# A change to a kernel

A Trainium2 kernel in raw Bass. Each change is traced through the code before it is run; then its result is given, and at the end why.

## The inputs

From the reference program:

~~~python
kernel_name = 'mk_adaln_d2_jaxref_r8_7abfa1'
~~~

The reference program's inputs, by name, type and shape:

~~~text
L0_attn_x: float32 [1, 1024, 256]
L0_attn_Wq: float32 [256, 256]
L0_attn_bq: float32 [256]
L0_attn_Wk: float32 [256, 256]
L0_attn_bk: float32 [256]
L0_attn_Wv: float32 [256, 256]
L0_attn_bv: float32 [256]
L0_attn_Wg: float32 [256, 256]
L0_attn_bg: float32 [256]
L0_attn_Wo: float32 [256, 256]
L0_attn_bo: float32 [256]
L0_ffn_gate_W_packed: int32 [2048, 128]
L0_ffn_gate_scales: float32 [2048, 8]
L0_ffn_up_W_packed: int32 [2048, 128]
L0_ffn_up_scales: float32 [2048, 8]
L0_ffn_down_W_packed: int32 [256, 1024]
L0_ffn_down_scales: float32 [256, 64]
L0_c: float32 [1, 256]
L0_wmod: float32 [256, 1536]
L1_attn_Wq: float32 [256, 256]
L1_attn_bq: float32 [256]
L1_attn_Wk: float32 [256, 256]
L1_attn_bk: float32 [256]
L1_attn_Wv: float32 [256, 256]
L1_attn_bv: float32 [256]
L1_attn_Wo: float32 [256, 256]
L1_attn_bo: float32 [256]
L1_ffn_ln1_w: float32 [256]
L1_ffn_ln2_w: float32 [256]
L1_ffn_Wq: float32 [256, 256]
L1_ffn_Wk: float32 [256, 256]
L1_ffn_Wv: float32 [256, 256]
L1_ffn_Wo: float32 [256, 256]
L1_ffn_A: float32 [256, 16]
L1_ffn_B: float32 [16, 1024]
L1_ffn_W_in_base: float32 [1024, 256]
L1_ffn_W_up_base: float32 [1024, 256]
L1_ffn_W_down: float32 [256, 1024]
L1_c: float32 [1, 256]
L1_wmod: float32 [256, 1536]
~~~

## The kernel

This version passes the check below. Parts that the changes do not touch are left out, as marked.

~~~python
from contextlib import ExitStack
import numpy as np
import concourse.bass as bass
from concourse import mybir
ALU = mybir.AluOpType
ACT = mybir.ActivationFunctionType
AX = mybir.AxisListType.X
F32 = mybir.dt.float32
F32R = mybir.dt.float32r
BF16 = mybir.dt.bfloat16
I32 = mybir.dt.int32
U16 = mybir.dt.uint16
P = 128
T = 1024
# ... lines 15 to 18 left out
KC = D // P
HALF = 512
NH = T // HALF
CHUNK = 64
F0, F1 = 2048, 1024
FC = (F0 // P, F1 // P)
FC_BASE = (0, F0 // P)
# ... lines 26 to 31 left out
def p1_banks():
    banks = []
    for blk, (g, c) in enumerate(BLOCKS):
        for ch in range(c + 1):
            for qt in range(4 * c, 4 * c + 4):
                w = min(HALF, (qt + 1) * P - ch * HALF)
                k = HALF // w
# ... lines 39 to 42 left out
BANKS_END = [max(i for i, x in enumerate(BANKS) if x[0] == blk) + 1 for blk in range(len(BLOCKS))]
STEPS = [(blk, g, c, kt) for blk, (g, c) in enumerate(BLOCKS) for kt in range(4 * c + 4)]
STEPS_END = [max(i for i, x in enumerate(STEPS) if x[0] == blk) + 1 for blk in range(len(BLOCKS))]
FULL = [blk for blk, (g, c) in enumerate(BLOCKS) if c == 1]
SPARE = len(STEPS) - 12
def p2_cols(c, kt):
    q0 = max(kt * P, c * HALF)
    return q0, (c + 1) * HALF - q0
# ... lines 51 to 55 left out
def attention_order(l):
# ... lines 57 to 75 left out
    def ready_score():
        if scores == 2 * len(STEPS):
            return None
        i, half = divmod(scores, 2)
# ... lines 80 to 93 left out
    while values < len(STEPS) or maxima or outs:
# ... lines 95 to 134 left out
        elif what == "score":
            i, half = divmod(scores, 2)
# ... lines 137 to 144 left out
        else:
# ... lines 146 to 151 left out
            if values == STEPS_END[blk]:
                order.append(("copy", blk))
# ... lines 154 to 159 left out
def build(nc, a, out):
    ctx = ExitStack()
    with ctx:
# ... lines 163 to 179 left out
        hT = sb("hT", [P, KC, T])
# ... lines 181 to 186 left out
        attT = (hT, hT, attT2)
        woT = [sb(f"woT{i}", [P, KC, D]) for i in range(2)]
        (wmod0, raw0), (wmod1,), (scale,), (parts, vp), (b_hi, m_hi) = overlay(
            [("wmod0", [P, KC, 1536], F32), ("raw0", [P, 5, KC, D], F32)],
            [("wmod1", [P, KC, 1536], F32)],
            [("scale", [P, 4, 6 * P], F32)],
# ... lines 193 to 195 left out
        ((wf_hi, wf_lo, gl, it, it_hi, it_lo, packed, wd, nib, sgn, dbl, r16), (v1, g, qT, km, _, _, cum), (_, nat),
         (qr, kr)) = overlay(
            [("wf_hi", [P, 2, 6 * P], F32R), ("wf_lo", [P, 2, 6 * P], F32R), ("gl", [P, 2, HALF], F32),
             ("it", [P, 2, HALF], F32), ("it_hi", [P, 2, HALF], F32R), ("it_lo", [P, 2, HALF], F32R),
# ... lines 200 to 205 left out
            [("qr", [P, NH, H, HALF], BF16), ("kr", [P, NH, H, HALF], BF16)])
        nat3 = nat[:, :].rearrange("p (m x) -> p m x", m=3)
        (qk,), (pt,), (parts3,) = overlay([("qk", [P, NT, 2 * D], F32)], [("pt", [P, 4, 2, HALF], F32)],
                                          [("parts3", [P, 16, HALF], BF16)])
        late = parts3[:, 8:14, :].rearrange("p (a b) t -> p a b t", a=2)
        early = qr[:, 1, 0:6, :].rearrange("p (a b) t -> p a b t", a=2)
        def piece(l, n, half):
            if n < 2:
                return parts[:, n, :, half * HALF:(half + 1) * HALF]
            if half == 0:
                return early[:, n - 2, :, :]
            return late[:, n - 2, :, :] if l else parts2[:, n - 2, :, HALF:T]
        t1 = sb("t1", [P, 2, HALF])
        t2 = sb("t2", [P, 2, HALF])
# ... lines 220 to 231 left out
        gate = sb("gate", [P, 2, 12])
        gtmp = sb("gtmp", [P, 3, 2, 12])
        gbo = sb("gbo", [P, 2, KC])
        gate16 = sb("gate16", [P, KC])
# ... lines 236 to 243 left out
        spin = sb("spin", [P, HALF], BF16)
# ... lines 245 to 261 left out
        psum = ctx.enter_context(nc.psum_tensor("psum", [P, 8, HALF], F32))
        bank = [psum[:, i, :] for i in range(8)]
        scr = nc.dram_tensor("parts_scratch", [4, 3, P, T], BF16, kind="Internal").ap()
        names = """ld_x ld_vec ld_wmod0 ld_wmod0b ld_raw0 ld_bias ld_rope ld_packed ld_wmod1
# ... lines 266 to 272 left out
            att_t at_e wo_m ysem bt x_upd
            qt sp_h sp_r sp_m sp_l sp_p qr_ld0 qr_ld1 qr_ld2 qr_ld3 qr_ld4 qr_ld5 qr_ld6 qr_ld7 vp_e
            p1_s p1_mx m_max m_step m_t m_c m_ld0 m_ld1 s2 ex pv ob ot at_r
            u_t ss_ok ss_ve ss_sd ss_rs dg rb_m rb_ok a_f a_hi_s woa_m woa_ok ab
            z_m z_ok ha_m mm_f mm_h mm_ok bst h_f h_hi_s h_ok fs
            dq w_sc wf_h wf_l g_m u_m gl_s it_s it_h it_l fdn out_done""".split()
        names += [f"{z}w{i}" for z in "qk" for i in range(4)]
        names += [f"nat{i}" for i in range(FC[1])] + [f"ld_scale{i}" for i in range(4)]
        S = {n: sem(n) for n in names}
        def low_part(l, w):
            return (S["sp_l"], 2 * l + w + 1) if w < 2 else (S["sp_p"], 6 * l + w - 1)
        def split_bank(l, w):
            return w if l == 0 else w % 4
        def att_bank(k, half, dt):
# ... lines 287 to 292 stand in the diff
            def load(dst, src, s):
                sp.dma_start(dst, src).then_inc(S[s], 16)
            xin = a["L0_attn_x"].rearrange("o (t p) d -> p (o t) d", p=P)
            load(x[:, 0:4, :], xin[:, 0:4, :], "ld_x")
            load(x[:, 4:8, :], xin[:, 4:8, :], "ld_x")
            for i, n in enumerate(["L0_c", "L1_c"]):
                load(vrow[2 * i:2 * i + 2, :], a[n].rearrange("o (c p) -> (o c) p", p=P), "ld_vec")
            for i, n in enumerate(["L0_attn_bo", "L1_attn_bv", "L1_attn_bo", "L1_ffn_ln1_w", "L1_ffn_ln2_w"]):
                load(vrow[4 + 2 * i:6 + 2 * i, :], a[n].rearrange("(c p) -> c p", p=P), "ld_vec")
            load(brow[:, :], a["bias_rows"].rearrange("(c p) -> c p", p=P), "ld_bias")
            wm0 = a["L0_wmod"].rearrange("(c p) n -> p c n", p=P)
            load(wmod0[:, :, 0:512], wm0[:, :, 0:512], "ld_wmod0")
            for i, n in enumerate("qkvgo"):
# ... lines 306 to 316 left out
            for i, n in enumerate("qkvo"):
# ... lines 318 to 326 left out
            for i, n in enumerate("qkvo"):
                load(raw[:, i], a[f"L1_ffn_W{n}"].rearrange("(o p) k -> p o k", p=P), "ld_raw2")
            sp.wait_ge(S["mod_mm"], 3)
            for j in range(FC[0] // 2):
                if j >= 4:
                    sp.wait_ge(S["w_sc"], 2 * (j - 4) + 2)
                for m, n in enumerate(["gate", "up"]):
                    load(scale[:, j % 4, m * D:(m + 1) * D],
                         a[f"L0_ffn_{n}_scales"][:, j * D:(j + 1) * D].unsqueeze(1).to_broadcast([8, 16, D]), f"ld_scale{j % 4}")
                load(scale[:, j % 4, 2 * D:3 * D],
                     a["L0_ffn_down_scales"][8 * j:8 * j + 8, :].unsqueeze(1).to_broadcast([8, 16, D]), f"ld_scale{j % 4}")
            def parts_out(l, half, dt):
                for is_k in range(2):
                    w2 = 2 * dt + is_k
                    tok = slice(half * HALF, (half + 1) * HALF)
                    sp.wait_ge(*low_part(l, 4 * half + w2))
                    sp.dma_start(scr[w2, :, :, tok].rearrange("s p t -> p s t"), piece(l, w2, half)).then_inc(S[f"{'qk'[is_k]}w{2 * half + dt}"], 16)
            def spread(l, half, g):
                tok = slice(half * HALF, (half + 1) * HALF)
                heads = slice(4 * (g % 2), 4 * (g % 2) + 4)
                for is_k, dst in enumerate((qr, kr)):
                    sp.wait_ge(S[f"{'qk'[is_k]}w{2 * half + g // 2}"], 16 * (l + 1))
                    for first, part, n in ((0, 0, 3), (3, is_k, 2), (5, 2 * is_k, 1)):
                        src = scr[2 * (g // 2) + is_k, part:part + n].rearrange("s (d h) t -> (s d) h t", d=DH)
                        sp.dma_start(dst[DH * first:DH * (first + n), half, 4 * g:4 * g + 4, :], src[:, heads, tok]
# ... lines 352 to 382 left out
            for f in range(FC[1]):
                for m, n in enumerate(["W_in_base", "W_up_base", "W_down"]):
# ... lines 385 to 392 left out
        def _(pe):
            def mm3(dst, st_hi, st_lo, mv_hi, mv_lo, first, last):
                pe.matmul(dst, st_hi, mv_hi, start=first, stop=False)
                pe.matmul(dst, st_hi, mv_lo, start=False, stop=False)
                return pe.matmul(dst, st_lo, mv_hi, start=False, stop=last)
            def layer_norm(n):
                for u in range(4):
                    half, dt = divmod(u, 2)
# ... lines 401 to 408 left out
            def token_major(t, dst, c0, c1, b0=None):
                for kc in range(KC):
                    m = mm3(dst, h_hi[:, kc, t * P:(t + 1) * P], h_lo[:, kc, t * P:(t + 1) * P],
# ... lines 412 to 420 left out
                    pe.wait_ge(S["att_w"], 8 * k + (4 * half + 4 if k == 0 or half == 0 else 8))
                    for j in range(4):
                        m = pe.transpose(bank[att_bank(k, half, dt)][:, j * P:(j + 1) * P],
                                         att[:, 4 * half + j, dt * P:(dt + 1) * P], ident[:, :])
                    m.then_inc(S["att_t"], 1)
            def out_projection(k, u, kcs=range(KC)):
                half, dt = divmod(u, 2)
                pe.wait_ge(S["at_e"], 4 * k + 2 * half + 2)
                for kc in kcs:
                    m = pe.matmul(bank[wo_bank(k, u)][:, :], woT[k][:, kc, dt * P:(dt + 1) * P],
                                  attT[k][:, kc, half * HALF:(half + 1) * HALF],
                                  start=kc == 0, stop=kc == KC - 1)
                if kc == KC - 1:
# ... lines 434 to 440 stand in the diff
                        for dt in range(KC):
                            m = pe.transpose(bank[6 + v % 2][:, j * D + dt * P:j * D + (dt + 1) * P],
                                             y[:, dt, (2 * v + j) * P:(2 * v + j + 1) * P], ident[:, :])
                    m.then_inc(S["bt"], 1)
            def mlp_in(f, n):
                i, half = divmod(n, 2)
                N = 2 * FC_BASE[f] + n
                b = i % 2
                if half == 0:
                    pe.wait_ge(S["wf_l"], 2 * (FC_BASE[f] + i + 1))
                if N:
                    pe.wait_ge(S["gl_s"], N)
                tok = slice(half * HALF, (half + 1) * HALF)
                for kc in range(KC):
                    w = slice(kc * P, (kc + 1) * P)
                    m = mm3(bank[4][:, :], wf_hi[:, b, w], wf_lo[:, b, w], h_hi[:, kc, tok], h_lo[:, kc, tok],
                            kc == 0, kc == KC - 1 and f == 0)
                if f == 1:
                    if i == 0:
                        pe.wait_ge(S["mm_ok"], half + 1)
                    m = pe.matmul(bank[4][:, :], b_hi[0:96, i * P:(i + 1) * P], m_hi[0:96, tok],
# ... lines 462 to 468 stand in the diff
                            kc == 0, kc == KC - 1)
                m.then_inc(S["u_m"], 1)
            def mlp_down(f, n):
# ... lines 472 to 478 stand in the diff
                            it_hi[:, N % 2, :], it_lo[:, N % 2, :], i == 0, i == FC[f] - 1)
                m.then_inc(S["fdn"], 1)
            def mlp(f):
                units = 2 * FC[f]
                for n in range(units + 1):
                    if n < units:
                        mlp_in(f, n)
                    if n >= 1:
                        mlp_down(f, n - 1)
            pe.wait_ge(S["ident_ok"], 2)
            pe.wait_ge(S["ld_vec"], 16 * 7)
            pe.transpose(bank[4][:, 0:7 * KC], vrow[:, :], ident[0:7 * KC, 0:7 * KC]).then_inc(S["vec_t"], 1)
            def modulation(wmod, l, b, j):
# ... lines 492 to 529 left out
            def kv_pair(t):
# ... lines 531 to 535 left out
                for f in range(2):
                    for r in range(2):
                        rows = slice(CHUNK * r, CHUNK * (r + 1))
# ... lines 539 to 541 left out
            def out_pair(t):
# ... lines 543 to 546 left out
                for f in range(2):
                    for r in range(2):
                        c = 2 * t + r
                        rows = slice(CHUNK * r, CHUNK * (r + 1))
# ... lines 551 to 589 left out
            pe.wait_ge(S["gl_s"], 2 * FC[0])
# ... lines 591 to 625 left out
            def low_rank_out(half):
                pe.wait_ge(S["at_e"], 8 + 2 * half + 2)
                for kc in range(KC):
                    m = pe.matmul(bank[(4, 2)[half]][0:96, :], woa[:, kc, :],
                                  attT[2][:, kc, half * HALF:(half + 1) * HALF], start=kc == 0, stop=kc == KC - 1)
                m.then_inc(S["z_m"], 1)
            def low_rank_in(half):
                pe.wait_ge(S["h_ok"], 2 * half + 2)
                tok = slice(half * HALF, (half + 1) * HALF)
                for kc in range(KC):
                    m = mm3(bank[half][0:96, :], a_hi[:, kc, :], a_lo[:, kc, :], h_hi[:, kc, tok], h_lo[:, kc, tok],
                            kc == 0, kc == KC - 1)
                m.then_inc(S["ha_m"], 1)
            def attention(l):
# ... lines 640 to 656 left out
                for what, i, *at in ORDER[l]:
# ... lines 658 to 683 left out
                    elif what == "score":
# ... lines 685 to 696 left out
                        for j in range(2):
                            h = 4 * gp + 2 * at[0] + j
                            m = pe.matmul(bank[4 + 2 * at[0] + j][:, 0:w], kr[0:PARTS_ROWS + 3, kt // 4, h, (kt % 4) * P:(kt % 4 + 1) * P],
                                          qr[0:PARTS_ROWS + 3, c, h, q0 - c * HALF:HALF], start=True, stop=not is_diag(c, kt))
# ... lines 701 to 707 left out
                    elif what == "value":
# ... lines 709 to 716 left out
                        for j in range(4):
                            m = pe.matmul(bank[3][32 * j:32 * j + 32, q0 - c * HALF:q0 - c * HALF + w],
# ... lines 719 to 753 left out
            for v in range(4):
                pe.wait_ge(S["ln_f"], 12 + 2 * (v // 2) + 2)
                for j in range(2):
                    for dt in range(KC):
                        m = pe.transpose(bank[4 + v][:, j * D + dt * P:j * D + (dt + 1) * P],
                                         hT[:, dt, (2 * v + j) * P:(2 * v + j + 1) * P], ident[:, :])
# ... lines 760 to 767 left out
            for w in range(8):
# ... lines 769 to 772 left out
                tok = slice(half * HALF, (half + 1) * HALF)
                for kc in range(KC):
                    c0 = is_k * D + dt * P
                    m = mm3(bank[w % 4][:, :], w_hi[:, kc, c0:c0 + P], w_lo[:, kc, c0:c0 + P],
                            h_hi[:, kc, tok], h_lo[:, kc, tok], kc == 0, kc == KC - 1)
# ... lines 778 to 792 left out
        def _(act):
            def weight_hi(i, dst, off):
# ... lines 795 to 804 left out
                act.copy(dst[:, :, off:off + D], src).then_inc(S["wt_hi"], 1)
# ... lines 806 to 808 left out
            def layer_norm_mod(n):
                l, second = divmod(n, 2)
                act.wait_ge(S["mod_ok"], (1, 2, 3, 3)[n])
                for u in range(4):
                    half, dt = divmod(u, 2)
                    act.wait_ge(S["ln_t"], 4 * n + u + 1)
                    act.activation(hT[:, dt, half * HALF:(half + 1) * HALF], bank[u][:, :], ACT.Identity,
                                   scale=onep[:, l, 6 * second + 2 + dt:6 * second + 3 + dt],
                                   bias=mod[:, l, 6 * second + dt:6 * second + dt + 1]).then_inc(S["ln_f"], 1)
            def attention_out(k, half):
                for dt in range(KC):
                    act.wait_ge(S["att_t"], 4 * k + 2 * half + dt + 1)
                    b, dst = bank[att_bank(k, half, dt)], attT[k][:, dt, half * HALF:(half + 1) * HALF]
                    if k == 1:
                        q = act.activation(dst, b[:, :], ACT.Identity, bias=vec[:, 3, dt:dt + 1])
                    else:
                        q = act.copy(dst, b[:, :])
                    q.then_inc(S["at_e"], 1)
            def projected(k, first=0, last=4):
                act.wait_ge(S["mod_ok"], k + 2)
                for u in range(first, last):
                    half, dt = divmod(u, 2)
                    act.wait_ge(S["wo_m"], 4 * k + u + 1)
                    act.activation(y[:, dt, half * HALF:(half + 1) * HALF], bank[wo_bank(k, u)][:, :], ACT.Identity,
                                   scale=gate[:, k, 4 + dt:5 + dt], bias=gbo[:, k, dt:dt + 1]).then_inc(S["ysem"], 1)
            def v_copy(l, t, src):
# ... lines 835 to 837 left out
                act.copy(vp[:, t, :, 0:DH], src[:, 0:D].rearrange("p (h d) -> p h d", h=H)
                         ).then_inc(S["vp_e"], 1)
            def split_hi(l, w):
                half, n = divmod(w, 4)
# ... lines 842 to 846 left out
                act.copy(piece(l, n, half)[:, (0, 2)[n % 2], :], bank[split_bank(l, w)][:, :]
                         ).then_inc(S["sp_h"], 1)
            def split_middle(l, w):
                act.wait_ge(S["sp_r"], 8 * l + w + 1)
                half, n = divmod(w, 4)
                act.copy(piece(l, n, half)[:, 1, :], rest[:, w % 4, :]
# ... lines 853 to 859 left out
            def mlp_operand_hi(u):
                half, dt = divmod(u, 2)
                act.wait_ge(S["h_f"], u + 1)
                act.copy(h_hi[:, dt, half * HALF:(half + 1) * HALF], t2[:, u % 2, :]).then_inc(S["h_hi_s"], 1)
            def attention(l):
                act.activation(sd[:, 0:1], minus1[:, :], ACT.Exp)
                for what, i, *at in ORDER[l]:
                    if what == "score":
# ... lines 868 to 877 left out
                        act.activation(pt[:, n % 4, :, 0:w], psum[:, b:b + 2, 0:w], ACT.Exp, scale=0.25
# ... lines 879 to 885 left out
                    elif what == "rowmax":
# ... lines 887 to 890 left out
                        act.copy(m3T[0:48, n % 2, :], bank[at[0]][:, :].bitcast(BF16)[0:48, 0:P]
                                 ).then_inc(S["m_c"], 1)
                        if n == 0:
                            split_middle(0, 6)
                            split_middle(0, 7)
                    elif what == "max" and i in V_BEHIND[l]:
                        v_copy(l, V_BEHIND[l][i], bank[3])
                    elif what == "max" and l == 0 and i == BANKS_END[0]:
                        split_middle(0, 4)
                        split_middle(0, 5)
                    elif what == "copy":
                        n = 8 * l + i
                        act.wait_ge(S["pv"], 2 * (len(STEPS) * l + STEPS_END[i]))
                        if n >= 2:
                            act.wait_ge(S["ot"], n - 1)
                        act.copy(osb[:, n % 2, :], bank[3][:, :]).then_inc(S["ob"], 1)
# ... lines 907 to 913 stand in the diff
                else:
                    act.wait_ge(S[f"nat{i}"], 48)
                    src = nat3[:, :, i * D:(i + 1) * D]
                act.copy(wf_hi[:, i % 2, :].rearrange("p (m k) -> p m k", k=D), src).then_inc(S["wf_h"], 2)
            def low_rank_tanh(half):
                act.wait_ge(S["z_m"], half + 1)
                act.activation(t1[0:96, half, :], bank[(4, 2)[half]][0:96, :], ACT.Tanh).then_inc(S["z_ok"], 1)
            def mlp(f, func):
                units = 2 * FC[f]
                for n in range(units + 1):
                    N = 2 * FC_BASE[f] + n
# ... lines 925 to 935 stand in the diff
            act.wait_ge(S["vec_t"], 1)
            act.copy(vec[:, :, :], bank[4][:, 0:7 * KC].rearrange("p (i c) -> p i c", c=KC)).then_inc(S["vec_ok"], 1)
            act.wait_ge(S["vec_ok"], 1)
            act.activation(silc[:, :, :], vec[:, 0:2, :], ACT.Silu).then_inc(S["silu_c"], 1)
            layer_norm_std(0)
            for i in range(4):
                weight_hi(i, w_hi, i * D)
            layer_norm_mod(0)
            weight_hi(4, woT[0], 0)
            for s in range(NT + 1):
                if s < NT:
                    vg = bank[5 + 2 * (s % 2)]
                    act.wait_ge(S["vj"], s + 1)
                    act.copy(v1[:, s, :, 0:P], vg[:, 0:D].rearrange("p (f k) -> p f k", f=2)).then_inc(S["v_b"], 1)
                    act.copy(g[:, s, :], vg[:, D:2 * D]).then_inc(S["g_b"], 1)
                if s >= 1:
                    act.wait_ge(S["rp_add"], s)
                    act.activation(t2[:, (s - 1) % 2, :], qk[:, s - 1, :], ACT.Exp, bias=minus1[:, :]).then_inc(S["el_ex"], 1)
            act.wait_ge(S["g_b"], 8)
            act.activation(g[:, :, :], g[:, :, :], ACT.Sigmoid).then_inc(S["sg"], 1)
            for t in range(NT):
                if 2 <= t < 6:
                    weight_hi(t + 3, (w_hi, w_hi, w_hi, woT[1])[t - 2], (0, D, 2 * D, 0)[t - 2])
                act.wait_ge(S["q_t"], t + 1)
                act.copy(qT[:, :, t * P:(t + 1) * P], bank[t % 2][:, 0:D].rearrange("p (c k) -> p c k", c=KC)
                         ).then_inc(S["q_e"], 1)
            attention_out(0, 0)
            attention_out(0, 1)
            projected(0)
            mlp_weights_hi(0, 0)
# ... lines 966 to 976 stand in the diff
                v_copy(0, t, bank[5 + 2 * (t % 2)])
            split(0, 4)
            for t in range(4, 6):
                v_copy(0, t, bank[5 + 2 * (t % 2)])
            for w in range(4, 8):
                split_hi(0, w)
            attention(0)
            projected(1, 0, 1)
            attention_out(1, 1)
            projected(1, 1, 4)
            act.wait_ge(S["woa_m"], 1)
            act.copy(woa[:, :, :], bank[1][:, 0:192].rearrange("p (c k) -> p c k", c=KC)).then_inc(S["woa_ok"], 1)
            layer_norm_std(3)
# ... lines 990 to 998 left out
            for half in range(2):
                act.wait_ge(S["rb_m"], half + 1)
                act.copy(rb[:, half * HALF:(half + 1) * HALF], bank[4 + half][:, :]).then_inc(S["rb_ok"], 1)
            for u in range(4):
                half, dt = divmod(u, 2)
                act.wait_ge(S["a_f"], u + 1)
                act.copy(h_hi[:, dt, half * HALF:(half + 1) * HALF], t2[:, u % 2, :]).then_inc(S["a_hi_s"], 1)
            split(1, 8)
            for t in range(4):
                v_copy(1, t, bank[4 + t])
            attention(1)
            low_rank_tanh(0)
            attention_out(2, 1)
# ... lines 1012 to 1022 stand in the diff
            def weight_lo(i, off):
                dve.wait_ge(S["wt_hi"], i + 1)
                src = raw0[:, i] if i < 5 else raw[:, (i - 5) % 4]
                dve.tensor_tensor(w_lo[:, :, off:off + D], src, w_hi[:, :, off:off + D].bitcast(F32),
                                  ALU.subtract).then_inc(S["wt_lo"], 1)
            def layer_norm_stats(n, t0):
                for t in range(t0, t0 + 2):
                    if n == 0:
                        dve.wait_ge(S["ld_x"], 32)
                    else:
                        dve.wait_ge(S["x_upd"], 4 * (n - 1) + t // 2 + 1)
                    dve.bn_stats(stats[:, t, :], x[:, t, :]).then_inc(S["ln_stats"], 1)
# ... lines 1035 to 1037 left out
            def layer_norm(n):
                dve.wait_ge(S["ln_mv"], 8 * n + 8)
                dve.tensor_scalar(ve[:, :], mv[:, :, 1], 1e-5, None, ALU.add).then_inc(S["ln_ve"], 1)
# ... lines 1041 to 1043 left out
                for t in range(NT):
# ... lines 1045 to 1047 left out
                    dve.tensor_scalar(dst, src, mv[:, t, 0:1], rs[:, t:t + 1],
                                      ALU.subtract, ALU.mult).then_inc(S["ln_xn"], 1)
            def halves(n, first=0, last=4):
                for u in range(first, last + 1):
                    if u < last:
                        half, dt = divmod(u, 2)
                        dve.wait_ge(S["ln_f"], 4 * n + u + 1)
                        tok = slice(half * HALF, (half + 1) * HALF)
                        dve.tensor_copy(h_hi[:, dt, tok], hT[:, dt, tok]).then_inc(S["ln_hi"], 1)
                    if u > first:
                        half, dt = divmod(u - 1, 2)
                        dve.wait_ge(S["ln_hi"], 4 * n + u)
                        tok = slice(half * HALF, (half + 1) * HALF)
                        dve.tensor_tensor(h_lo[:, dt, tok], hT[:, dt, tok], h_hi[:, dt, tok].bitcast(F32),
                                          ALU.subtract).then_inc(S["ln_hl"], 1)
# ... lines 1063 to 1065 left out
            def modulation_first():
                modulation_copy(0, 0, 5, 0, 4)
                dve.wait_ge(S["mod_cp"], 1)
                dve.tensor_scalar(onep[:, 0, 0:4], mod[:, 0, 0:4], 1.0, None, ALU.add).then_inc(S["mod_ok"], 1)
            def modulation_rest(l):
                dve.wait_ge(S["mod_cp"], l + 2)
                dve.wait_ge(S["ln_f"], 4)
                dve.tensor_scalar(onep[:, l, :], mod[:, l, :], 1.0, None, ALU.add)
                dve.tensor_scalar(gtmp[:, 0, l, :], mod[:, l, :], 0.0, 2.0, ALU.is_ge, ALU.mult)
                dve.tensor_scalar(gtmp[:, 1, l, :], mod[:, l, :], -1.0, None, ALU.mult).then_inc(S["mod_1"], 1)
# ... lines 1076 to 1080 left out
                dve.scalar_tensor_tensor(gate[:, l, :], gtmp[:, 0, l, :], -1.0, gtmp[:, 1, l, :], ALU.add, ALU.mult
                                         ).then_inc(S["mod_2"], 1)
                dve.wait_ge(S["mod_2"], l + 1)
                if l == 0:
                    dve.tensor_scalar(gate16[:, :], gate[:, 0, 10:12], 16.0, None, ALU.mult)
                dve.wait_ge(S["vec_ok"], 1)
                dve.tensor_tensor(gbo[:, l, :], gate[:, l, 4:6], vec[:, 2 + 2 * l, :], ALU.mult
# ... lines 1088 to 1092 left out
            def rope_cos(l, t):
# ... lines 1094 to 1102 left out
                dve.tensor_tensor(z[0], z[1], c, ALU.mult).then_inc(S["rp_t1"], 1)
            def rope_sin(l, t):
                if l == 0 and t >= 2:
                    dve.wait_ge(S["el_f"], t - 1)
                for i in range(2):
# ... lines 1108 to 1113 left out
                    q = dve.tensor_tensor(z[0], z[1], s, ALU.mult)
                q.then_inc(S["rp_t2"], 1)
            def rope_add(l, t):
                dve.wait_ge(S["rp_t1"], 8 * l + t + 1)
                dve.wait_ge(S["rp_t2"], 8 * l + t + 1)
                dve.scalar_tensor_tensor(qk[:, t, :], t1[:, t % 2, :], 1.0 - l, t2[:, t % 2, :], ALU.add, ALU.add
                                         ).then_inc(S["rp_add"], 1)
            def update(r):
                dve.wait_ge(S["ln_xn"], 8 * (r + 1))
                for v in range(4):
                    dve.wait_ge(S["bt"], 4 * r + v + 1)
                    dve.tensor_tensor(x[:, 2 * v:2 * v + 2, :], bank[6 + v % 2][:, :].rearrange("p (t d) -> p t d", t=2),
                                      x[:, 2 * v:2 * v + 2, :], ALU.add).then_inc(S["x_upd"], 1)
# ... lines 1127 to 1130 left out
            def split(l, first=0, last=8):
                for w in range(first, last + 1):
                    if w < last:
                        half, n = divmod(w, 4)
# ... lines 1135 to 1137 left out
                        dve.tensor_tensor(rest[:, w % 4, :], bank[split_bank(l, w)][:, :],
                                          piece(l, n, half)[:, (0, 2)[n % 2], :], ALU.subtract
                                          ).then_inc(S["sp_r"], 1)
                    if first < w <= 2:
                        half, n = divmod(w - 1, 4)
                        dve.wait_ge(S["sp_m"], 8 * l + w)
                        dve.tensor_tensor(piece(l, n, half)[:, (2, 0)[n % 2], :], rest[:, (w - 1) % 4, :],
                                          piece(l, n, half)[:, 1, :], ALU.subtract).then_inc(S["sp_l"], 1)
            def scaled_product(u, w, f_sem, ok_sem, ok_base):
                half, dt = divmod(u, 2)
                tok = slice(half * HALF, (half + 1) * HALF)
# ... lines 1149 to 1151 left out
                dve.scalar_tensor_tensor(t2[:, u % 2, :], hT[:, dt, tok], vec[:, w, dt:dt + 1], rb[:, tok],
                                         ALU.mult, ALU.mult).then_inc(S[f_sem], 1)
            def scaled_low(u, hi_sem, ok_sem):
                half, dt = divmod(u, 2)
                tok = slice(half * HALF, (half + 1) * HALF)
                dve.wait_ge(S[hi_sem], u + 1)
                dve.tensor_tensor(h_lo[:, dt, tok], t2[:, u % 2, :], h_hi[:, dt, tok].bitcast(F32),
                                  ALU.subtract).then_inc(S[ok_sem], 1)
            def low_rank_halves():
# ... lines 1161 to 1163 left out
                dve.tensor_tensor(a_lo[:, :, :], a_rep[:, :, :], a_hi[:, :, :].bitcast(F32), ALU.subtract
# ... lines 1165 to 1171 left out
                dve.tensor_tensor(b_hi[32:64, :], b_raw[32:64, :], b_hi[32:64, :].bitcast(F32), ALU.subtract
# ... lines 1173 to 1181 left out
            def attention(l):
                for what, i, *at in ORDER[l]:
# ... lines 1184 to 1203 left out
                    elif what == "out":
# ... lines 1205 to 1212 left out
                        dve.tensor_tensor(att[:, 4 * c:4 * c + 4, 4 * gp * DH:4 * (gp + 1) * DH].rearrange(
                            "p t (h d) -> p t h d", h=4), b[:, :, :, 0:DH],
                            rd[:, :, :].unsqueeze(3).to_broadcast([P, 4, 4, DH]), ALU.mult).then_inc(S["att_w"], 1)
            def dequantise_bits(i):
                j, odd = divmod(i, 2)
                g2 = packed[:, 0:2 * F0].bitcast(U16).rearrange("p (m f k two) -> p m f k two", m=2, f=FC[0], two=2)
# ... lines 1219 to 1232 left out
                q.then_inc(S["dq"], 1)
            def dequantise_value(i):
                dve.wait_ge(S["dq"], 5 * i + 2)
                dve.tensor_scalar(nib[:, :], nib[:, :], 0x3E00, None, ALU.bitwise_or).then_inc(S["dq"], 1)
                dve.wait_ge(S["dq"], 5 * i + 3)
                dve.tensor_scalar(dbl[:, :], nib[:, :].bitcast(BF16), 2.0, -0.25, ALU.mult, ALU.add
                                  ).then_inc(S["dq"], 1)
                dve.wait_ge(S["dq"], 5 * i + 4)
                dve.tensor_tensor(dbl[:, :], dbl[:, :], nib[:, :].bitcast(BF16), ALU.min
                                  ).then_inc(S["dq"], 1)
                dve.wait_ge(S["dq"], 5 * i + 5)
                dve.tensor_tensor(nib[:, :], dbl[:, :].bitcast(U16), sgn[:, :], ALU.bitwise_or
                                  ).then_inc(S["nib_ok"], 1)
# ... lines 1246 to 1252 stand in the diff
                                  wf_hi[:, i % 2, :].bitcast(F32).rearrange("p (m k) -> p m k", k=D),
                                  ALU.subtract).then_inc(S["wf_l"], 2)
            def mlp(f):
                units = 2 * FC[f]
                for n in range(units):
                    N = 2 * FC_BASE[f] + n
# ... lines 1259 to 1265 stand in the diff
                    if f == 0 and n // 2 + 2 < FC[f]:
                        (dequantise_bits, dequantise_value)[n % 2](n // 2 + 2)
            dve.memset(ones[:, :], 1.0)
            for t0 in range(0, NT, 2):
                layer_norm_stats(0, t0)
            layer_norm(0)
            modulation_first()
            for i in range(2):
                weight_lo(i, i * D)
            halves(0, 0, 2)
            for i in range(2, 4):
                weight_lo(i, i * D)
# ... lines 1278 to 1295 left out
            def denominators(t):
# ... lines 1297 to 1300 left out
                dve.tensor_scalar(rc[:, 0, :, :], b[:, :, P:VW], 1e-6, None, ALU.add).then_inc(S["cd"], 1)
# ... lines 1302 to 1306 left out
            def normalise(t):
                dve.wait_ge(S["cr"], t + 1)
                b = bank[4 + t % 2][:, 0:2 * VW].rearrange("p (f e) -> p f e", f=2)
                dve.tensor_tensor(att[:, t, :].rearrange("p (f h d) -> p f h d", f=2, h=8),
                                  b[:, :, 0:P].rearrange("p f (h d) -> p f h d", h=8),
                                  rc[:, 1, :, :].unsqueeze(3).to_broadcast([P, 2, 8, DH]), ALU.mult
                                  ).then_inc(S["ca"], 1)
            dve.wait_ge(S["const_ok"], 1)
            for c in range(16):
# ... lines 1316 to 1321 left out
                dve.tensor_tensor(dst, b, bd[:, :].unsqueeze(1).to_broadcast([P, 2, VW]), ALU.mult
# ... lines 1323 to 1325 left out
                if c > 0:
# ... lines 1327 to 1330 left out
                    dve.tensor_tensor(cum[:, c % 4, :, :], cum[:, (c - 1) % 4, :, :], km[:, c % 2, :, :], ALU.add
# ... lines 1332 to 1369 left out
            dve.tensor_scalar(ve[:, :], ss[:, :], 1.0 / D, 1e-6, ALU.mult, ALU.add).then_inc(S["ss_ve"], 1)
# ... lines 1371 to 1373 left out
            for t in range(NT):
                dve.tensor_scalar(t1[:, t // 4, (t % 4) * P:(t % 4 + 1) * P], ident[:, :], rs[:, t:t + 1], None, ALU.mult
# ... lines 1376 to 1381 left out
            split(1)
            attention(1)
            for half in range(2):
                if half:
                    mlp_weights_lo(1, 0)
                dve.wait_ge(S["ha_m"], half + 1)
                dve.wait_ge(S["z_ok"], half + 1)
                dve.scalar_tensor_tensor(t2[0:96, half, :], t1[0:96, half, :], 0.1, bank[half][0:96, :],
                                         ALU.mult, ALU.mult).then_inc(S["mm_f"], 1)
                dve.wait_ge(S["mm_f"], half + 1)
                tok = slice(half * HALF, (half + 1) * HALF)
                dve.tensor_copy(m_hi[0:96, tok], t2[0:96, half, :]).then_inc(S["mm_h"], 1)
                dve.wait_ge(S["mm_h"], half + 1)
# ... lines 1395 to 1405 stand in the diff
            pool.memset(ident[:, :], 0.0).then_inc(S["idz"], 1)
            pool.memset(bd[:, :], 1.0).then_inc(S["idz"], 1)
            pool.memset(minus1[:, :], -1.0)
            pool.memset(spin[:, :], 1.0).then_inc(S["spin_ok"], 1)
            pool.memset(tri[:, :], 0.0).then_inc(S["idz"], 1)
            pool.wait_ge(S["idz"], 3)
            pool.affine_select(out=ident[:, :], in_=ident[:, :], compare_op=ALU.not_equal, fill=1.0, base=0,
                               pattern=[[-1, P]], channel_multiplier=1).then_inc(S["ident_ok"], 1)
            pool.wait_ge(S["ident_ok"], 1)
            pool.tensor_scalar(identb[:, :], ident[:, :], 1.0, None, ALU.mult).then_inc(S["ident_ok"], 1)
            blocks = bd[:, 0:P].rearrange("p (h d) -> p h d", d=DH)
            pool.affine_select(out=blocks, in_=blocks, compare_op=ALU.is_ge, fill=0.0, base=0,
                               pattern=[[-DH, 8], [0, DH]], channel_multiplier=1).then_inc(S["idz"], 1)
# ... lines 1419 to 1430 left out
            pool.tensor_scalar(bpart[:, 0, :], brow[:, :], 1.0, None, ALU.mult).then_inc(S["bias_s"], 1)
            pool.wait_ge(S["bias_s"], 1)
            pool.tensor_tensor(brow[:, :], brow[:, :], bpart[:, 0, :], ALU.subtract).then_inc(S["bias_s"], 1)
            pool.wait_ge(S["bias_s"], 2)
            pool.tensor_scalar(bpart[:, 1, :], brow[:, :], 1.0, None, ALU.mult).then_inc(S["bias_s"], 1)
            pool.wait_ge(S["bias_s"], 3)
            pool.tensor_tensor(bpart[:, 2, :], brow[:, :], bpart[:, 1, :], ALU.subtract).then_inc(S["bias_s"], 1)
# ... lines 1438 to 1440 left out
            for i in range(3):
                q = pool.tensor_scalar(a_rep[:, :, 32 * i:32 * i + R], a_nat[:, :, :], 1.0, None, ALU.mult)
            q.then_inc(S["a_rep_ok"], 1)
            pool.wait_ge(S["sg"], 1)
            for t in range(NT):
                pool.wait_ge(S["ca"], t + 1)
                pool.tensor_tensor(att[:, t, :], att[:, t, :], g[:, t, :], ALU.mult).then_inc(S["att_w"], 1)
            def minus_ones(i):
                if i == 0:
                    pool.wait_ge(S["wf_l"], 2 * FC[0])
                pool.wait_ge(S["it_l"], 2 * FC[0] - 3 + i)
                pool.memset(kr[PARTS_ROWS:PARTS_ROWS + 3, i // 2, 8 * (i % 2):8 * (i % 2) + 8, :].bitcast(F32),
                            float(np.array([0xBF80BF80], np.uint32).view(np.float32)[0])).then_inc(S["kr_ones"], 1)
                pool.wait_ge(S["kr_ones"], i + 1)
            def mlp(f):
                def scaled(i):
# ... lines 1457 to 1459 left out
                        pool.wait_ge(S["wf_l"], 2 * (i - 1))
                    sc = scale[:, i // 2 % 4, :]
                    pool.tensor_tensor(
                        wd[:, i % 2, 0:2 * D].rearrange("p (m c k) -> p m c k", m=2, c=KC),
                        nib[:, 0:2 * D].bitcast(BF16).rearrange("p (m c k) -> p m c k", m=2, c=KC),
                        sc[:, 0:2 * D].rearrange("p (m o k) -> p m o k", m=2, o=2)[:, :, i % 2, :].unsqueeze(2).to_broadcast([P, 2, KC, P]),
                        ALU.mult)
                    pool.tensor_tensor(wd[:, i % 2, 2 * D:3 * D], nib[:, 2 * D:3 * D].bitcast(BF16), sc[:, 2 * D:3 * D],
                                       ALU.mult).then_inc(S["w_sc"], 1)
                if f == 0:
                    scaled(0)
                    scaled(1)
                    pool.wait_ge(S["mod_mm"], 3)
# ... lines 1473 to 1483 stand in the diff
                        scaled(n // 2 + 2)
                    if f == 0 and n >= 2 * FC[f] - 4:
                        minus_ones(n - 2 * FC[f] + 4)
            mlp(0)
            def low_parts(l, first, last):
                for w in range(first, last):
                    half, n = divmod(w, 4)
                    pool.wait_ge(S["sp_m"], 8 * l + w + 1)
                    pool.tensor_tensor(piece(l, n, half)[:, (2, 0)[n % 2], :], rest[:, w % 4, :],
                                       piece(l, n, half)[:, 1, :], ALU.subtract).then_inc(S["sp_p"], 1)
            def attention(l):
                for blk, (g, c) in enumerate(BLOCKS):
                    n = len(BLOCKS) * l + blk
                    b = n % 2
                    if l == 0 and blk == 1:
                        low_parts(0, 4, 8)
                    if c:
                        pool.wait_ge(S["m_max"], len(FULL) * l + FULL.index(blk) + 1)
                    else:
                        pool.wait_ge(S["p1_mx"], len(BANKS) * l + BANKS_END[blk])
# ... lines 1504 to 1506 left out
                    pool.tensor_scalar(m3[:, b, 0, :, :], m, 1.0, None, ALU.mult).then_inc(S["m_step"], 1)
                    pool.wait_ge(S["m_step"], 4 * n + 1)
                    pool.tensor_tensor(mr[:, :, :], m, m3[:, b, 0, :, :], ALU.subtract).then_inc(S["m_step"], 1)
                    pool.wait_ge(S["m_step"], 4 * n + 2)
                    pool.tensor_scalar(m3[:, b, 1, :, :], mr[:, :, :], 1.0, None, ALU.mult).then_inc(S["m_step"], 1)
                    pool.wait_ge(S["m_step"], 4 * n + 3)
                    pool.tensor_tensor(m3[:, b, 2, :, :], mr[:, :, :], m3[:, b, 1, :, :], ALU.subtract
# ... lines 1514 to 1539 left out
def kernel(**inputs):
# ... lines 1541 to 1548 left out
    pair = _np.arange(F0).reshape(FC[0] // 2, P, 2).transpose(0, 2, 1).reshape(-1)
# ... lines 1550 to 1555 left out
    for n in ("L1_ffn_W_in_base", "L1_ffn_W_up_base"):
        given[n] = _np.ascontiguousarray(
            inputs[n].reshape(FC[1], P, KC, P).transpose(0, 3, 2, 1).reshape(F1, D))
# ... lines 1559 to 1571 left out
~~~

## The check

Each version is built for the chip and then run in the instruction-level simulator with its race detector on. The run must end, and the outputs must be finite and agree with the reference within bounds. A version can fail by a data race, a semaphore race, a deadlock, NaN or inf, wrong values, a read of memory that it has not written, or a refusal by the build. The simulator fills memory that was never written with NaN and refuses most reads of bytes that still belong to an earlier tile.

## Change 1, to the kernel above

~~~diff
--- before.py
+++ after.py
@@ -287,6 +287,9 @@
             return ((6, 7, 0, 1) if k == 0 else (0, 1, 6, 7))[2 * half + dt]
         def wo_bank(k, u):
             return ((2, 3, 4, 5) if k == 0 else (0, 1, 4, 5))[u]
+        QUARTER = HALF // 2
+        def pieces(N):
+            return N + (N >= 2 * FC[0]) + (N >= 2 * (FC[0] + FC[1]))
         block = ctx.enter_context(nc.Block())
         @block.sync
         def _(sp):
@@ -434,7 +437,7 @@
                     m.then_inc(S["wo_m"], 1)
             def update(r, first=0, last=4):
                 for v in range(first, last):
-                    pe.wait_ge(S["ysem"], 4 * r + 2 * (v // 2) + 2)
+                    pe.wait_ge(S["ysem"], 4 * r + 2 * (r // 2) + ((2, 2, 4, 6) if r % 2 else (2, 2, 4, 4))[v])
                     if v >= 2:
                         pe.wait_ge(S["x_upd"], 4 * r + v - 1)
                     for j in range(2):
@@ -462,7 +465,7 @@
                                   start=False, stop=True)
                 m.then_inc(S["g_m"], 1)
                 if N:
-                    pe.wait_ge(S["it_s"], N)
+                    pe.wait_ge(S["it_s"], pieces(N))
                 for kc in range(KC):
                     w = slice(2 * P + kc * P, 2 * P + (kc + 1) * P)
                     m = mm3(bank[5][:, :], wf_hi[:, b, w], wf_lo[:, b, w], h_hi[:, kc, tok], h_lo[:, kc, tok],
@@ -472,7 +475,17 @@
                 i, half = divmod(n, 2)
                 N = 2 * FC_BASE[f] + n
                 b = i % 2
-                pe.wait_ge(S["it_l"], N + 1)
+                if n == 2 * FC[f] - 1:
+                    for c in range(2):
+                        pe.wait_ge(S["it_l"], pieces(N) + c + 1)
+                        tok = slice(c * QUARTER, (c + 1) * QUARTER)
+                        for dt in range(KC):
+                            w = slice(4 * P + dt * P, 4 * P + (dt + 1) * P)
+                            m = mm3(bank[2 * half + dt][:, tok], wf_hi[:, b, w], wf_lo[:, b, w],
+                                    it_hi[:, N % 2, tok], it_lo[:, N % 2, tok], False, c == 1 and dt < KC)
+                        m.then_inc(S["fdn"], 1)
+                    return
+                pe.wait_ge(S["it_l"], pieces(N) + 1)
                 for dt in range(KC):
                     w = slice(4 * P + dt * P, 4 * P + (dt + 1) * P)
                     m = mm3(bank[2 * half + dt][:, :], wf_hi[:, b, w], wf_lo[:, b, w],
@@ -907,7 +920,7 @@
             def mlp_weights_hi(f, i):
                 n = FC_BASE[f] + i
                 if n >= 2:
-                    act.wait_ge(S["fdn"], 2 * (n - 1))
+                    act.wait_ge(S["fdn"], pieces(2 * (n - 1)))
                 if f == 0:
                     act.wait_ge(S["w_sc"], i + 1)
                     src = wd[:, i % 2, :].rearrange("p (m k) -> p m k", k=D)
@@ -925,11 +938,18 @@
                     if n < units:
                         act.wait_ge(S["g_m"], N + 1)
                         if N >= 2:
-                            act.wait_ge(S["it_s"], N - 1)
+                            act.wait_ge(S["it_s"], pieces(N - 1))
                         act.activation(gl[:, N % 2, :], bank[4][:, :], func, scale=(4.0, 1.0)[f]).then_inc(S["gl_s"], 1)
-                        act.wait_ge(S["it_s"], N + 1)
+                        if n == units - 1:
+                            act.wait_ge(S["fdn"], pieces(N - 1))
+                            for c in range(2):
+                                tok = slice(c * QUARTER, (c + 1) * QUARTER)
+                                act.wait_ge(S["it_s"], pieces(N) + c + 1)
+                                act.copy(it_hi[:, N % 2, tok], it[:, N % 2, tok]).then_inc(S["it_h"], 1)
+                            continue
+                        act.wait_ge(S["it_s"], pieces(N) + 1)
                         if N >= 2:
-                            act.wait_ge(S["fdn"], N - 1)
+                            act.wait_ge(S["fdn"], pieces(N - 1))
                         act.copy(it_hi[:, N % 2, :], it[:, N % 2, :]).then_inc(S["it_h"], 1)
                     if n % 2 == 0 and n // 2 + 1 < FC[f]:
                         mlp_weights_hi(f, n // 2 + 1)
@@ -966,11 +986,12 @@
             layer_norm_std(1)
             layer_norm_mod(1)
             mlp(0, ACT.Gelu_apprx_tanh)
-            for u in range(4):
-                half, dt = divmod(u, 2)
-                act.wait_ge(S["fdn"], 2 * FC[0] - 1 + half)
-                act.activation(y[:, dt, half * HALF:(half + 1) * HALF], bank[u][:, :], ACT.Identity,
-                               scale=gate16[:, dt:dt + 1]).then_inc(S["ysem"], 1)
+            for tok, done in ((slice(0, HALF), 2 * FC[0] - 1), (slice(HALF, HALF + QUARTER), 2 * FC[0]),
+                              (slice(HALF + QUARTER, 2 * HALF), 2 * FC[0] + 1)):
+                act.wait_ge(S["fdn"], done)
+                for dt in range(KC):
+                    act.activation(y[:, dt, tok], bank[2 * (tok.start // HALF) + dt][:, tok.start % HALF:(tok.stop - 1) % HALF + 1], ACT.Identity,
+                                   scale=gate16[:, dt:dt + 1]).then_inc(S["ysem"], 1)
             layer_norm_std(2)
             layer_norm_mod(2)
             for t in range(4):
@@ -1012,11 +1033,11 @@
             mlp_weights_hi(1, 0)
             low_rank_tanh(1)
             mlp(1, ACT.Silu)
-            for u in range(4):
-                half, dt = divmod(u, 2)
-                act.wait_ge(S["fs"], u + 1)
-                act.activation(y[:, dt, half * HALF:(half + 1) * HALF], hT[:, dt, half * HALF:(half + 1) * HALF],
-                               ACT.Identity, scale=gate[:, 1, 10 + dt:11 + dt]).then_inc(S["ysem"], 1)
+            for i, tok in enumerate((slice(0, HALF), slice(HALF, HALF + QUARTER), slice(HALF + QUARTER, 2 * HALF))):
+                for dt in range(KC):
+                    act.wait_ge(S["fs"], 2 * i + dt + 1)
+                    act.activation(y[:, dt, tok], hT[:, dt, tok], ACT.Identity, scale=gate[:, 1, 10 + dt:11 + dt]
+                                   ).then_inc(S["ysem"], 1)
         @block.vector
         def _(ve_):
             dve = ve_
@@ -1246,7 +1267,7 @@
             def mlp_weights_lo(f, i):
                 n = FC_BASE[f] + i
                 if n >= 2:
-                    dve.wait_ge(S["fdn"], 2 * (n - 1))
+                    dve.wait_ge(S["fdn"], pieces(2 * (n - 1)))
                 src = wd[:, i % 2, :].rearrange("p (m k) -> p m k", k=D) if f == 0 else nat3[:, :, i * D:(i + 1) * D]
                 dve.wait_ge(S["wf_h"], 2 * n + 2)
                 dve.tensor_tensor(wf_lo[:, i % 2, :].rearrange("p (m k) -> p m k", k=D), src,
@@ -1259,7 +1280,20 @@
                     dve.wait_ge(S["gl_s"], N + 1)
                     dve.wait_ge(S["u_m"], N + 1)
                     if N >= 2:
-                        dve.wait_ge(S["it_l"], N - 1)
+                        dve.wait_ge(S["it_l"], pieces(N - 1))
+                    if n == units - 1:
+                        for c in range(2):
+                            tok = slice(c * QUARTER, (c + 1) * QUARTER)
+                            dve.tensor_tensor(it[:, N % 2, tok], bank[5][:, tok], gl[:, N % 2, tok], ALU.mult
+                                              ).then_inc(S["it_s"], 1)
+                        dve.wait_ge(S["fdn"], pieces(N - 1))
+                        dve.wait_ge(S["it_l"], pieces(N))
+                        for c in range(2):
+                            tok = slice(c * QUARTER, (c + 1) * QUARTER)
+                            dve.wait_ge(S["it_h"], pieces(N) + c + 1)
+                            dve.tensor_tensor(it_lo[:, N % 2, tok], it[:, N % 2, tok], it_hi[:, N % 2, tok].bitcast(F32),
+                                              ALU.subtract).then_inc(S["it_l"], 1)
+                        continue
                     dve.tensor_tensor(it[:, N % 2, :], bank[5][:, :], gl[:, N % 2, :], ALU.mult).then_inc(S["it_s"], 1)
                     if n % 2 == 0 and n // 2 + 1 < FC[f]:
                         mlp_weights_lo(f, n // 2 + 1)
@@ -1395,11 +1429,12 @@
                 dve.tensor_tensor(m_hi[64:96, tok], t2[64:96, half, :], m_hi[64:96, tok].bitcast(F32), ALU.subtract
                                   ).then_inc(S["mm_ok"], 1)
             mlp(1)
-            for u in range(4):
-                half, dt = divmod(u, 2)
-                dve.wait_ge(S["fdn"], 2 * (FC[0] + FC[1]) - 1 + half)
-                tok = slice(half * HALF, (half + 1) * HALF)
-                dve.tensor_tensor(hT[:, dt, tok], bank[u][:, :], hT[:, dt, tok], ALU.add).then_inc(S["fs"], 1)
+            for tok, done in ((slice(0, HALF), 2 * (FC[0] + FC[1])), (slice(HALF, HALF + QUARTER), 2 * (FC[0] + FC[1]) + 1),
+                              (slice(HALF + QUARTER, 2 * HALF), 2 * (FC[0] + FC[1]) + 2)):
+                dve.wait_ge(S["fdn"], done)
+                for dt in range(KC):
+                    dve.tensor_tensor(hT[:, dt, tok], bank[2 * (tok.start // HALF) + dt][:, tok.start % HALF:(tok.stop - 1) % HALF + 1],
+                                      hT[:, dt, tok], ALU.add).then_inc(S["fs"], 1)
             update(3)
         @block.gpsimd
         def _(pool):
@@ -1473,11 +1508,11 @@
                     pool.wait_ge(S["wt_hi"], 5)
                     pool.wait_ge(S["wt_lo"], 4)
                     pool.memset(vp[:, :, :, :], 1.0).then_inc(S["vp_ones"], 1)
-                for n in range(2 * FC[f]):
+                for n in range(2 * FC[f] - 1):
                     N = 2 * FC_BASE[f] + n
-                    pool.wait_ge(S["it_h"], N + 1)
+                    pool.wait_ge(S["it_h"], pieces(N) + 1)
                     if N >= 2:
-                        pool.wait_ge(S["fdn"], N - 1)
+                        pool.wait_ge(S["fdn"], pieces(N - 1))
                     pool.tensor_tensor(it_lo[:, N % 2, :], it[:, N % 2, :], it_hi[:, N % 2, :].bitcast(F32),
                                        ALU.subtract).then_inc(S["it_l"], 1)
                     if n % 2 == 1 and f == 0 and n // 2 + 2 < FC[f]:
~~~

### Trace

1. Hunks in order:
   - `QUARTER`=256 and `pieces(N)` are added, counting semaphore increments.
   - PE `update` gets a new `ysem` target table.
   - `mlp_in` waits `it_s` at `pieces(N)`.
   - `mlp_down` splits the last unit into two column quarters of bank `2*half+dt`, with two `fdn` increments.
   - ACT `mlp_weights_hi` and `mlp` use `pieces`; the last unit does two `it_hi` copies and then `continue`.
   - ACT after `mlp(0)` evacuates banks 0 to 3 in three token pieces, with six `ysem` increments.
   - The ACT tail follows `fs` in six steps.
   - DVE `mlp_weights_lo` and `mlp` change; DVE takes over `it_lo` for the last unit.
   - The DVE tail reads the banks in three pieces.
   - The Pool loop shrinks to `range(2 * FC[f] - 1)`.

2. `pieces`: `FC`=(16, 8), so N runs 0..31 for f=0 and 32..47 for f=1. The units ending each phase are N=31 and N=47, each with two increments. After N=0..30 a counter holds 31=pieces(31). After N=31 it holds 33=pieces(32). Unit 32 makes it 34=pieces(32)+1. Before N=47 it holds 48=pieces(47), and at the end 50=pieces(48). The counting function is consistent.

3. `ysem`: the rounds produce 4, 6, 4 and 6 increments, so their bases are 0, 4, 10 and 14. `4 * r + 2 * (r // 2)` gives 0, 4, 10, 14. For odd r, v=0,1 need the first half (2), v=2 needs tokens 512..767 (4) and v=3 needs the rest (6). The table `(2, 2, 4, 6)` matches.

4. Does the last unit's `it_l` mix two producers badly? Pool makes increments 1..31 for N=0..30. DVE executes `dve.wait_ge(S["it_l"], pieces(N))`, that is 31, before making 32 and 33. PE waits 32 and then 33. For N=32, Pool waits `it_h` at 34, which ACT reaches only after `it_s` 34, from a DVE multiply queued behind both DVE subtractions on a FIFO engine. That semaphore order holds.

5. Slot reuse in the last unit: `it` slot 1 was last read for N=29, and `it_l`>=pieces(30)=30 covers it. `it_hi` and `it_lo` slot 1 were last read by `mlp_down` 29, and `fdn`>=30 covers them on ACT and on DVE. The ACT `continue` skips `mlp_weights_hi` only at n=31, which is odd, so no weight step is lost. DVE's `continue` likewise loses nothing, since `dequantise` there needs n//2+2<16.

6. Matmul flags: `False, c == 1 and dt < KC`. Since dt is 0 or 1, `dt < KC` is always true, so the first quarter never carries stop and the second does. Start is False in both, which is right because i=0 opened the bank. The Trainium skill's PSUM page says the last flag has no observable effect on hardware and that a synchronised read of a partial sum is allowed. The missing stop alone therefore settles nothing against the values.

7. Is the read of quarter 0 separated from PE's write of quarter 1? In `mlp_down` at N=31, half=1, the banks are 2 and 3:
   - c=0 writes columns 0..255 of banks 2 and 3, then `m.then_inc(S["fdn"], 1)` makes `fdn` 32.
   - c=1 waits only `it_l`>=33 and writes columns 256..511 of the same banks 2 and 3.
   - ACT's second piece has done=2*16=32. It executes `act.wait_ge(S["fdn"], done)` and reads `bank[2][:, 0:256]` and then `bank[3][:, 0:256]`.
   
   Could something hold PE's c=1 until ACT has read? `it_l` 33 comes from DVE, which needs `it_h` 33, made by ACT's copies before its `fdn` 32 read. Nothing after that read feeds PE's c=1. Conversely, ACT's wait of 32 does not include c=1, which is 33. The two accesses are unordered in both directions.

8. The columns are disjoint, but the bank and all four quadrants are shared. The Trainium skill's PSUM page states that a TensorE write and a ScalarE read on one bank and quadrant collide even at disjoint columns, and that guarding must be by bank rather than address. The old code waited `2 * FC[0] - 1 + half`, so it read banks 2 and 3 only after the last write into them. This is a PSUM bank conflict.

9. The same pattern recurs at the tail of f=1. DVE waits `fdn` at 49 and reads `bank[2][:, 0:256]`, while PE's c=1 write of N=47 into bank 2 is signalled only by 50. VectorE against TensorE on one bank is also unordered.

10. Half 0 is sound: N=30 is its last unit, `fdn` reaches 31 after it and 48 after N=46. The targets 31 and 2*24=48 match. Banks 0 and 1 are not written by N=31.

11. Pool loop: `if f == 0 and n >= 2 * FC[f] - 4: minus_ones(n - 2 * FC[f] + 4)` sits inside it. Previously n=28..31 gave i=0..3. Now n stops at 30, so i=0,1,2 only. `scaled` loses nothing, as n=31 gives 17, which is not below 16. `minus_ones(3)` is lost, though. It fills `kr[PARTS_ROWS:PARTS_ROWS + 3, 1, 8:16, :]` with -1.

12. The consequence of that lost memset: `kr_ones` stops at 3, and PE's score matmul reads `kr[0:PARTS_ROWS + 3, kt // 4, h, ...]` for h=8..15 and kt>=4, where the three maximum rows now multiply leftover overlay bytes. Whether another engine waits for `kr_ones` 4 lies in left-out lines. If so, it hangs there; if not, the simulator refuses the read of bytes that still belong to an earlier tile. Pool's own `pool.wait_ge(S["kr_ones"], i + 1)` hints at ordering through later Pool signals. Either way this is reached in `attention(0)`, after the `mlp(0)` evacuation.

13. Tail `fs`: DVE makes six increments and ACT waits `2 * i + dt + 1`, which is 1..6 in the same order as the pieces. The slice `(tok.stop - 1) % HALF + 1` gives 512, 256 and 512, so the shapes agree.

14. Weighing: two faults stand. The missing `minus_ones(3)` is certain but bites later, in attention, as a hang or a refused read. The unordered ACT read and PE write in banks 2 and 3 occurs earlier, at the end of `mlp(0)`, and no semaphore closes it on any schedule. The expected first failure is a data race of the PSUM-bank kind, with a hang or a refused read from the lost memset as the alternative if the detector does not meet the bank overlap.

Verdict before the run: it fails with a data race (chance of passing: 3 in 100).

### Result

The version failed with a data race.

~~~text
PsumBankConflict: PSUM bank conflict (core 0): Activation READ(psum) and the earlier PE WRITE(psum) both use PSUM bank 2, partitions 0-31, and nothing orders them: the earlier instruction is PE instruction #934 and engine Activation is only synchronized with PE instructions through #931.
Prior Instruction I-1514 :  PE Matmult out=[dt.float32@psum_set+1280:[[4096, 128], [1, 256]]] in=[dt.float32r@it_hi_set+768:[[1024, 128], [1, 256]], dt.float32r@wf_lo_set+1280:[[1536, 128], [1, 128]]] start_tensor_calc=False stop_tensor_calc=True tile_size=(128, 128) tile_position=(0, 0) 
Current Instruction I-5262 : ACT Activation wait:S[fdn]>=32 out=[dt.float32@xn_set+512:[[2048, 128], [1, 256]]] in=[dt.float32@psum_set+1024:[[4096, 128], [1, 256]], 0, dt.float32@gate16_set:[[2, 128], [1, 1]], 0] func=ActivationFunctionType.Identity  update:S[ysem]++1
~~~

## Trying a fix

Steps 7 and 8 found this fault: ACT's `fdn`>=32 admits the read at psum+1024 of bank 2, while PE #934 writes psum+1280, signalled by 33. Step 9 gives the tail's twin, 49 against 50. Steps 11 and 12 give the lost `minus_ones(3)`, mended too.

~~~diff
--- before.py
+++ after.py
@@ -987,5 +987,5 @@
             layer_norm_mod(1)
             mlp(0, ACT.Gelu_apprx_tanh)
-            for tok, done in ((slice(0, HALF), 2 * FC[0] - 1), (slice(HALF, HALF + QUARTER), 2 * FC[0]),
+            for tok, done in ((slice(0, HALF), 2 * FC[0] - 1), (slice(HALF, HALF + QUARTER), 2 * FC[0] + 1),
                               (slice(HALF + QUARTER, 2 * HALF), 2 * FC[0] + 1)):
                 act.wait_ge(S["fdn"], done)
@@ -1430,5 +1430,5 @@
                                   ).then_inc(S["mm_ok"], 1)
             mlp(1)
-            for tok, done in ((slice(0, HALF), 2 * (FC[0] + FC[1])), (slice(HALF, HALF + QUARTER), 2 * (FC[0] + FC[1]) + 1),
+            for tok, done in ((slice(0, HALF), 2 * (FC[0] + FC[1])), (slice(HALF, HALF + QUARTER), 2 * (FC[0] + FC[1]) + 2),
                               (slice(HALF + QUARTER, 2 * HALF), 2 * (FC[0] + FC[1]) + 2)):
                 dve.wait_ge(S["fdn"], done)
@@ -1521,4 +1521,5 @@
                         minus_ones(n - 2 * FC[f] + 4)
             mlp(0)
+            minus_ones(3)
             def low_parts(l, first, last):
                 for w in range(first, last):
~~~

Targets 33 and 50 put both PE quarters before any read of banks 2 and 3; the quartered multiplies, copies, subtractions and evacuations stay. PE's last quarter waits on nothing after those reads, so no cycle arises. `minus_ones(3)` waits for `it_l` 32, which DVE makes without Pool's help, and restores `kr_ones` 4. The risk left is an unprinted wait on `fdn`, `it_l` or `ysem` with an old count, or a complaint about the first quarter's missing stop flag. Chance of passing: 82 in 100.

The patched version passed the check.

The run confirms that targets 33 and 50 close the bank conflict and that `minus_ones(3)` after `mlp(0)` is accepted; no run tested the hunks apart, and the patched version was not run on a chip. It is a cure. It gives up the overlap of the half-1 evacuation with PE's last quarter; bank 2 still waits for bank 3, as it did in the change. The quartered multiplies, copies and subtractions stay. The try's words that DVE makes `it_l` 32 without Pool's help go too far: DVE first waits for `it_l`>=31, and Pool makes those 31 increments. Pool has made them all before it reaches `minus_ones(3)`, so its wait for 32 can still be met.

## Why change 1 failed

The deciding rule is the one in step 8, from the Trainium skill's PSUM page. That page reports a hardware error and wrong data, so a run on the chip could raise that error and read wrong data whenever the two accesses overlap in time. The original kernel was protected by one `fdn` increment per whole unit, which came after the last write to both banks of the half.

The trace in hindsight. Steps 7 and 8 decided the case and hold. Step 9's VectorE twin was not run in its failing form; the patched version removes it. The lost `minus_ones(3)` of steps 11 and 12 is a real omission by count, and the patched version restores it after `mlp(0)`. What it would have caused was not run, and step 12's choice between a hang and a refused read rested on left-out lines. Step 5 is wrong that ACT's `continue` is taken only at n=31: in the second phase it is taken at n=15, which is also odd, so its conclusion that no weight step is lost stands.

To carry over. When a matmul into a PSUM bank is split by columns so that another engine can start reading earlier, check that every write to that bank and quadrant is ordered either before or after the read, since disjoint columns do not separate the two engines.
